# Shorter tail for the last expert tile: down projection reordered, final PSUM evacuation shared by ScalarE and VectorE

A Trainium2 kernel in raw Bass, reviewed for correctness before it was run.

## The reference

~~~python
import numpy as np
import jax
import jax.numpy as jnp
def _softmax(x, axis=-1):
    return jax.nn.softmax(x, axis=axis)
def _gelu(x):
    return jax.nn.gelu(x, approximate=True)
def _silu(x):
    return jax.nn.silu(x)
def _sigmoid(x):
    return jax.nn.sigmoid(x)
def _layernorm(x, axis=-1, eps=1e-05):
    m = jnp.mean(x, axis=axis, keepdims=True)
    v = jnp.var(x, axis=axis, keepdims=True)
    return (x - m) / jnp.sqrt(v + eps)
def _scatter_add(tgt, idx, src, axis=0):
    return tgt.at[idx].add(src)
def _segment_sum(src, seg, n):
    return jax.ops.segment_sum(src, seg, n)
kernel_name = 'mk_xattn_ffn_d1_seqx_r4_e65c50'
def setup_inputs(seed: int=0):
    np.random.seed(seed)
    _w = jnp.asarray
    def _rec_inputs():
        import jax
        import jax.numpy as jnp
        _rk = jax.random.key(seed)
        x = -0.000125 + 0.9999 * jax.random.normal(jax.random.fold_in(_rk, 1), (4, 512, 512), jnp.float32)
        _lenS = 512 - jax.random.randint(jax.random.fold_in(_rk, 7), (4,), 0, max(1, 512 // 4) + 1, jnp.int32)
        _lenS2 = 512 - jax.random.randint(jax.random.fold_in(_rk, 8), (4,), 0, max(1, 512 // 4) + 1, jnp.int32)
        fside_BxS2xS2_0 = -3.05549e-07 + 0.0199987 * jax.random.normal(jax.random.fold_in(_rk, 11), (4, 512, 512), jnp.float32)
        _ctx_1024P = jax.random.normal(jax.random.fold_in(_rk, 12), (4, 16, 256), jnp.float32)
        _ctx_1024c = jax.random.dirichlet(jax.random.fold_in(_rk, 512), 0.3 * jnp.ones((16,), jnp.float32), (4, 512))
        _ctx_1024t = jnp.einsum('bsk,bkd->bsd', _ctx_1024c, _ctx_1024P)
        _ctx_1024t = _ctx_1024t * jax.lax.rsqrt(jnp.mean(jnp.square(_ctx_1024t)) + 1e-12) * 0.953939
        ctx_1024 = 6.82029e-06 + 0.0200006 * (_ctx_1024t + 0.3 * jax.random.normal(jax.random.fold_in(_rk, 612), (4, 512, 256), jnp.float32))
        return (x, fside_BxS2xS2_0, ctx_1024)
    x, fside_BxS2xS2_0, ctx_1024 = _rec_inputs()
    def _L0_xattn_setup():
        import jax, jax.numpy as jnp
        import numpy as np
        EPS = 1e-06
        QMAX = 127.0
        def _smooth_quant_linear(x, w):
            amax_x = jnp.max(jnp.abs(x), axis=0)
            amax_w = jnp.max(jnp.abs(w), axis=0)
            s = jnp.sqrt(jnp.maximum(amax_x, EPS) / jnp.maximum(amax_w, EPS))
            s = jnp.maximum(s, EPS)
            xs = x / s
            ws = w * s
            x_scale = jnp.maximum(jnp.max(jnp.abs(xs), axis=-1, keepdims=True), EPS) / QMAX
            w_scale = jnp.maximum(jnp.max(jnp.abs(ws), axis=-1, keepdims=True), EPS) / QMAX
            x_q = jnp.clip(jnp.round(xs / x_scale), -QMAX, QMAX)
            w_q = jnp.clip(jnp.round(ws / w_scale), -QMAX, QMAX)
            return x_q @ w_q.T * x_scale * w_scale.T
        def _expert_forward(xe, guw, dw):
            h = _smooth_quant_linear(xe, guw)
            gate, up = jnp.split(h, 2, axis=-1)
            a = jax.nn.silu(gate) * up
            return _smooth_quant_linear(a, dw)
        key = jax.random.key(seed)
        k1, k2, k3 = jax.random.split(key, 3)
        E, T, D, I = (8, 512, 512, 256)
        x = jax.random.normal(k1, (E, T, D), dtype=jnp.float32)
        gate_up_weight = jax.random.normal(k2, (E, 2 * I, D), dtype=jnp.float32) * 0.02
        down_weight = jax.random.normal(k3, (E, D, I), dtype=jnp.float32) * 0.02
        return {'x': x, 'gate_up_weight': gate_up_weight, 'down_weight': down_weight}
    _L0_xattn_all = _L0_xattn_setup()
    _L0_xattn_in = {k: v for k, v in _L0_xattn_all.items() if k in ()}
    del _L0_xattn_all
    def _L0_ffn_setup():
        import jax, jax.numpy as jnp
        import numpy as np
        NUM_EXPERTS = 8
        EXPERTS_PER_TOK = 2
        key = jax.random.key(seed)
        k1, k2, k3, k4, k5 = jax.random.split(key, 5)
        B, T, D, F, E = (4, 256, 512, 256, NUM_EXPERTS)
        return {'x': jax.random.normal(k1, (B, T, D), dtype=jnp.float32), 'router_w': jax.random.normal(k2, (D, E), dtype=jnp.float32) * 0.02, 'gate_proj': jax.random.normal(k3, (E, D, F), dtype=jnp.float32) * 0.02, 'up_proj': jax.random.normal(k4, (E, D, F), dtype=jnp.float32) * 0.02, 'down_proj': jax.random.normal(k5, (E, F, D), dtype=jnp.float32) * 0.02}
    _L0_ffn_all = _L0_ffn_setup()
    _L0_ffn_in = {k: v for k, v in _L0_ffn_all.items() if k in ('router_w', 'gate_proj', 'up_proj', 'down_proj')}
    del _L0_ffn_all
    return {'x': x, 'fside_BxS2xS2_0': fside_BxS2xS2_0, 'ctx_1024': ctx_1024, 'L0_ffn_router_w': _L0_ffn_in['router_w'], 'L0_ffn_gate_proj': _L0_ffn_in['gate_proj'], 'L0_ffn_up_proj': _L0_ffn_in['up_proj'], 'L0_ffn_down_proj': _L0_ffn_in['down_proj']}
def reference(x, fside_BxS2xS2_0, ctx_1024, L0_ffn_router_w, L0_ffn_gate_proj, L0_ffn_up_proj, L0_ffn_down_proj):
    import jax
    import jax.numpy as jnp
    def _L0_xattn_ref(x, gate_up_weight, down_weight):
        import jax, jax.numpy as jnp
        import numpy as np
        EPS = 1e-06
        QMAX = 127.0
        def _smooth_quant_linear(x, w):
            amax_x = jnp.max(jnp.abs(x), axis=0)
            amax_w = jnp.max(jnp.abs(w), axis=0)
            s = jnp.sqrt(jnp.maximum(amax_x, EPS) / jnp.maximum(amax_w, EPS))
            s = jnp.maximum(s, EPS)
            xs = x / s
            ws = w * s
            x_scale = jnp.maximum(jnp.max(jnp.abs(xs), axis=-1, keepdims=True), EPS) / QMAX
            w_scale = jnp.maximum(jnp.max(jnp.abs(ws), axis=-1, keepdims=True), EPS) / QMAX
            x_q = jnp.clip(jnp.round(xs / x_scale), -QMAX, QMAX)
            w_q = jnp.clip(jnp.round(ws / w_scale), -QMAX, QMAX)
            return x_q @ w_q.T * x_scale * w_scale.T
        def _expert_forward(xe, guw, dw):
            h = _smooth_quant_linear(xe, guw)
            gate, up = jnp.split(h, 2, axis=-1)
            a = jax.nn.silu(gate) * up
            return _smooth_quant_linear(a, dw)
        return jax.vmap(_expert_forward)(x, gate_up_weight, down_weight)
    def _L0_ffn_ref(x, router_w, gate_proj, up_proj, down_proj):
        import jax, jax.numpy as jnp
        import numpy as np
        NUM_EXPERTS = 8
        EXPERTS_PER_TOK = 2
        E, K = (NUM_EXPERTS, EXPERTS_PER_TOK)
        scores = jnp.einsum('btd,de->bte', x, router_w).astype(jnp.float32)
        routing_weights, routing_idx = jax.lax.top_k(jax.nn.softmax(scores, axis=-1), K)
        routing_weights = (routing_weights / jnp.sum(routing_weights, axis=-1, keepdims=True)).astype(x.dtype)
        onehot = jax.nn.one_hot(routing_idx, E, dtype=x.dtype)
        dispatch_mask = jnp.sum(onehot, axis=2)
        combine_weights = jnp.einsum('btke,btk->bte', onehot, routing_weights)
        dispatched = x[:, :, None, :] * dispatch_mask[..., None]
        gate = jnp.einsum('bted,edf->btef', dispatched, gate_proj)
        up = jnp.einsum('bted,edf->btef', dispatched, up_proj)
        act = jax.nn.silu(gate) * up
        expert_out = jnp.einsum('btef,efd->bted', act, down_proj)
        return jnp.einsum('bted,bte->btd', expert_out, combine_weights)
    x = x + _L0_xattn_ref(_layernorm(x, axis=-1), fside_BxS2xS2_0, ctx_1024)
    x = x + _L0_ffn_ref(_layernorm(x, axis=-1), L0_ffn_router_w, L0_ffn_gate_proj, L0_ffn_up_proj, L0_ffn_down_proj)
    return x
_drawn_inputs = setup_inputs
def setup_inputs(seed=0):
    import zlib
    import numpy as np
    out = dict(_drawn_inputs(seed))
    spreads = {}
    factors = {}
    for name, (base, spread) in spreads.items():
        noise = np.random.default_rng([zlib.crc32(name.encode()), seed]).standard_normal(out[name].shape)
        drawn = base * np.exp(spread * noise) if base else spread * noise
        out[name] = jnp.asarray(drawn.astype(out[name].dtype))
    for name, factor in factors.items():
        out[name] = (out[name] * factor).astype(out[name].dtype)
    return out
~~~

## The kernel before

This version passed the check below.

Parts that the change does not touch are left out, as marked.

~~~python
from contextlib import ExitStack
from functools import partial
import concourse.bass as bass
from concourse import mybir
F32 = mybir.dt.float32
F16 = mybir.dt.float16
BF16 = mybir.dt.bfloat16
I32 = mybir.dt.int32
ALU = mybir.AluOpType
ACT = mybir.ActivationFunctionType
AX = mybir.AxisListType
P = 128
LN_EPS = 1e-5
EPS = 1e-6
QMAX = 127.0
ROUND = 12582912.0
X_SCALE = 256.0
A_SCALE = 16.0
C_SCALE = 1024.0
LEAST = 1e30
def in_order(text):
    return [(entry.rsplit(" ", 1)[0], int(entry.rsplit(" ", 1)[1])) for entry in text.split(", ")]
EARLY = 9
FIRST = 11
SP_ORDER = in_order(
# ... lines 26 to 32 left out
POOL_ORDER = in_order(
# ... lines 34 to 41 left out
DVE_ORDER = in_order(
# ... lines 43 to 54 left out
ACT_ORDER = in_order(
# ... lines 56 to 70 left out
PE_ORDER = in_order(
# ... lines 72 to 87 left out
X_ON_VECTOR = 1
FILLERS = {
# ... lines 90 to 93 left out
class Signals:
    def __init__(self, nc, ctx):
        self.nc, self.ctx, self.made = nc, ctx, {}
    def __call__(self, name):
        if name not in self.made:
            self.made[name] = self.ctx.enter_context(self.nc.semaphore(name))
        return self.made[name]
class Ring:
    def __init__(self, order, banks, filled, taken, uses, every_other=()):
        self.banks, self.filled, self.taken, self.first = banks, filled, taken, {}
        n = 0
        for stage, b in order:
            if stage in uses or (stage, b % 2) in every_other:
                self.first[stage, b] = n
                n += uses.get(stage, 1)
    def before(self, stage, u, b):
        return self.first[stage, b] + u
    def bank(self, n):
        return self.banks[n % len(self.banks)]
    def fill(self, pe, stage, u, b):
        n = self.before(stage, u, b)
        if n >= len(self.banks):
            pe.wait_ge(self.taken, n - len(self.banks) + 1)
        return self.bank(n)
    def empty(self, eng, stage, u, b):
        n = self.before(stage, u, b)
        eng.wait_ge(self.filled, n + 1)
        return self.bank(n)
    def emptied(self, eng, stage, u, b):
        eng.wait_ge(self.taken, self.before(stage, u, b) + 1)
    def done(self, eng, stage, u, b):
        eng.wait_ge(self.filled, self.before(stage, u, b) + 1)
def upto(b, per_batch, j=None):
    return b * per_batch + (per_batch if j is None else j + 1)
def block_kernel(nc, x, w1, w2, router_w, gate_w, up_w, down_w, out):
    B, T, D = x.shape
    O1 = w1.shape[1]
    I = w2.shape[2]
    E, _, F = gate_w.shape
    J = T // P
    C = D // P
    IC = I // P
    FC = F // P
    NT = B * J
    N = B * T
    TOPK = 2
    TILES = (N * TOPK + E * (P - 1)) // P
    K = TOPK
    SLOTS = P // E
    MOST = TILES - EARLY
    GROUPS = [(0, 1), (2,), (3,)]
    group_of = {b: g for g, members in enumerate(GROUPS) for b in members}
    PHASES = ([(0, 0, EARLY, GROUPS[0])] if EARLY else []) + [(len(GROUPS) - 1, EARLY, MOST, range(B))]
    assert O1 == T == D and 2 * I == O1 and C * F == FC * D and E * SLOTS == P and SLOTS * P >= N
    assert EARLY * P <= len(GROUPS[0]) * T * TOPK - E * (P - 1) + P - 1 and B * J == NT and (K + 1) * P <= 512
    tokens_dram = nc.dram_tensor("tokens", (N + P, D), F32).ap()
    with ExitStack() as ctx:
        def sb(name, shape, dt):
            return ctx.enter_context(nc.sbuf_tensor(name, shape, dt))
        def ps(name):
            return ctx.enter_context(nc.psum_tensor(name, [P, 2, 512], F32))
        sem = Signals(nc, ctx)
        TOKEN_ROWS = 3
        WIDE = 8
# ... lines 158 to 224 left out
        def tmp(name, shape, dt):
            return part1.enter_context(nc.sbuf_tensor(name, shape, dt))
# ... lines 227 to 255 left out
        with ExitStack() as inputs:
            x_in = inputs.enter_context(nc.sbuf_tensor("x_in", [P, J, D], F32))
# ... lines 258 to 283 left out
        first_late = pool_order.index(("gather", EARLY))
        waiting = [stage for stage in pool_order[first_late + 1:] if stage[0] == "scatter"]
        pool_order = [stage for stage in pool_order if stage not in waiting] + [("gather", EARLY + n) for n in range(1, J)]
        to_scatter = waiting + [("scatter", i) for i in range(EARLY, TILES)]
        act_order.append(("x high", FIRST))
        dve_order.append(("x low", FIRST))
        for i in range(EARLY, TILES):
            if i + J < TILES:
                pool_order.append(("gather", i + J))
            for _ in range(2 if to_scatter[0] not in waiting and i % 3 == 0 else 1):
                if to_scatter and to_scatter[0][1] <= i:
                    pool_order.append(to_scatter.pop(0))
        for i in range(FIRST, TILES):
            act_order.append(("take y", i - 2))
            if i + 1 < TILES:
                pe_order.append(("x low", i + 1))
                act_order.append(("x high", i + 1))
                dve_order.append(("x low", i + 1))
            pe_order += [("up first", i), ("a low", i - 1), ("up rest", i), ("take y", i - 1)]
            act_order += [("a high", i - 1), ("gate", i)]
            dve_order += [("a low", i - 1), ("up", i)]
        act_order += [("take y", TILES - 2), ("a high", TILES - 1), ("take y", TILES - 1)]
        dve_order.append(("a low", TILES - 1))
        pe_order += [("a low", TILES - 1), ("take y", TILES - 1)]
        ring_t = Ring(pe_order, banks(bank_t), sem("t_filled"), sem("t_taken"),
                      {"w1 columns": C, "x columns": C, "w2 columns": IC, "a columns": IC, "x low": 1})
        ring_x = Ring(pe_order, [bank_r[:, 0]], sem("x_row_filled"), sem("x_row_taken"),
                      {"rows 1": 1, "rows 2": 1, "w2 scale row": 1, "place": 1}, [("a low", 0)])
        ring_w = Ring(pe_order, [bank_r[:, 1]], sem("w_row_filled"), sem("w_row_taken"),
                      {"rows 1": 1, "rows 2": 1, "w1 scale row": 1, "sort": 1, "indices": 1}, [("a low", 1)])
        ring_q = Ring(pe_order, banks(bank_q), sem("q_filled"), sem("q_taken"),
                      {"x transposed": C, "w1 transposed": C, "a transposed": IC, "w2 transposed": IC,
                       "tokens": 2, "scores": 1, "take y": 1})
        ring_h = Ring(pe_order, banks(bank_h), sem("h_filled"), sem("h_taken"), {"product 1": J, "product 2": J, "up first": 1})
        ring_a = (ring_x, ring_w)
        def xg(i):
            return rows_of_stage[:, i % 3] if i < EARLY else w1_in[:, (i - EARLY) % J, 0:D]
        def xg_before(i):
            if i < EARLY:
                return i - 3 if i >= 3 else None
            return i - J if i >= EARLY + J else None
        def gathered(i):
            return sem(f"early_gathered{i % 3}") if i < EARLY else sem(f"gathered{(i - EARLY) % J}")
        def times_gathered(i):
            return i // 3 + 1 if i < EARLY else (i - EARLY) // J + 1
        IN_STAGE = 6 if EARLY else 0
        def y(i):
# ... lines 331 to 333 left out
            return h[:, n] if n < J else xn[:, n - J, 0:D]
        def y_before(i):
            if i < IN_STAGE:
                return i - 3 if i >= 3 else None
            return i - 2 * J if i >= IN_STAGE + 2 * J else None
        NUMBERS = 4 + B + 1 + len(PHASES) + 4 + 2
# ... lines 340 to 348 left out
        def _(sp):
# ... lines 350 to 356 left out
            def load_w1(b):
# ... lines 358 to 360 left out
                else:
                    for n in range(2):
                        half = slice(n * D // 2, (n + 1) * D // 2)
                        sp.dma_start(w1_in[:, :, half], w1_dram[b][:, :, half]).then_inc(sem(f"w1_half{n}"), 16)
            def load_w2(b):
                if b > 0:
# ... lines 367 to 394 left out
            if EARLY:
                sp.wait_ge(sem("added"), 16 * EARLY)
            sp.sem_inc(sem("landed"), 1)
            for i in range(EARLY, TILES):
# ... lines 399 to 402 left out
        def _(pool):
# ... lines 404 to 453 left out
            def deviation(which, b):
# ... lines 455 to 457 left out
                if which == 1 and b > 1:
                    pool.wait_ge(sem("gap_ready"), group_of[b - 2] + 1)
                pool.tensor_scalar(r, v[:, :, 1], LN_EPS, None, ALU.add).then_inc(done, 1)
                pool.tensor_scalar(s, v[:, :, 0], -1.0, None, ALU.mult).then_inc(done, 1)
                pool.wait_ge(done, upto(b, 3, 1))
                pool.tensor_tensor(r, r, power[:, 0, 0:J], ALU.pow).then_inc(done, 1)
                pool.wait_ge(done, upto(b, 3, 2))
                pool.tensor_tensor(s, s, r, ALU.mult).then_inc(sem(f"shift{which}"), 1)
            def root(which, b):
                q, s = ratio[which][:, b % 2], smooth[which][:, b % 2, 1]
                done = sem(f"root{which}")
                pool.wait_ge(sem(f"w_clamped{which}"), upto(b, 2))
                pool.wait_ge(sem(f"x_clamped{which}"), upto(b, 1))
                pool.tensor_tensor(q, q, clamped[which][:, b % 2, 0], ALU.mult).then_inc(done, 1)
                pool.wait_ge(done, upto(b, 3, 0))
                pool.tensor_tensor(s, q, power[:, 1, 0:chunks[which]], ALU.pow).then_inc(done, 1)
                pool.wait_ge(done, upto(b, 3, 1))
                pool.tensor_scalar(s, s, EPS, None, ALU.max).then_inc(done, 1)
            def smooth_w1(b):
                ring_w.emptied(pool, "rows 1", 0, b)
                for j in range(0, J, J // 2):
                    rows = w1_in[:, j:j + J // 2, 0:D]
                    pool.tensor_tensor(rows, rows, spread(row_s1[:], [P, J // 2, D], 1), ALU.mult).then_inc(sem("ws_ready"), 1)
            def smooth_w2(b):
                ring_w.emptied(pool, "rows 2", 0, b)
                pool.tensor_tensor(w2_in[:, :, 0:I], w2_in[:, :, 0:I], spread(row_s2[:], [P, J, I], 1), ALU.mult).then_inc(sem("ds_ready"), 1)
            def gate_times_up(b):
                if b > 0:
                    ring_q.done(pool, "a transposed", IC - 1, b - 1)
                for j in range(0, J, 2):
                    pool.wait_ge(sem("silu_done"), upto(b, J // 2, j // 2))
                    pool.tensor_tensor(av[:, j:j + 2, 0:I], h[:, j:j + 2, 0:I], h[:, j:j + 2, I:2 * I], ALU.mult).then_inc(sem("a_ready"), 1)
            def gap_of(g):
                m = len(GROUPS[g])
# ... lines 492 to 495 left out
                pool.wait_ge(sem("shift1"), GROUPS[g][-1] + 1)
                pool.tensor_tensor(gap[:, 0:m], gap[:, 0:m], rstd[:, first:first + m, 1], ALU.mult).then_inc(sem("gap_ready"), 1)
            def residual(b):
                pool.wait_ge(sem("x_again"), 16 * upto(b, 1))
# ... lines 500 to 514 left out
                    ring_t.done(pool, "x low", 0, before)
                rows = tokens_dram[0:T * len(GROUPS[0])] if i < EARLY else tokens_dram
                pool.indirect_dma_start(out=xg(i), out_offset=None, in_=rows,
                                        in_offset=bass.IndirectOffsetOnAxis(ap=gather_at[:, i:i + 1], axis=0)
                                        ).then_inc(gathered(i), 16)
            def scatter(i):
                phase = phase_of[i]
                if i == PHASES[phase][1]:
                    for b in PHASES[phase][3]:
                        pool.wait_ge(sem(f"x1_stored{b}"), 16)
                    pool.wait_ge(sem("scatter_ready"), phase + 1)
                if i < EARLY:
                    if i > 0:
                        pool.wait_ge(sem("added"), 16 * i)
                    landing = sem("added")
                else:
                    before = pool.value_load(scatter_after[0:1, i:i + 1], min_val=1, max_val=MOST)
                    pool.wait_ge(sem("landed"), before)
                    hold(pool, i)
                    landing = sem(f"added{(i - EARLY) % (2 * J)}")
                ring_q.emptied(pool, "take y", 0, i)
                pool.indirect_dma_start(out=out, out_offset=bass.IndirectOffsetOnAxis(ap=scatter_at[:, i:i + 1], axis=0),
                                        in_=y(i), in_offset=None, compute_op=ALU.add).then_inc(landing, 16)
            in_turn(pool_order, {"gather": gather, "scatter": scatter, "deviation 1": partial(deviation, 0), "deviation 2": partial(deviation, 1),
                                 "root 1": partial(root, 0), "root 2": partial(root, 1), "smooth w1": smooth_w1,
                                 "smooth w2": smooth_w2, "gate times up": gate_times_up, "residual": residual, "gap": gap_of, "low": low})
        @block.vector
        def _(dve):
            def centre(_):
                dve.wait_ge(sem("means"), 1)
                dve.tensor_tensor(rwc[:], rw[:], spread(bank_h[:, 1, 0:E], [P, C, E], 1), ALU.subtract).then_inc(sem("centred"), 1)
            def moments(which, src, b):
                st, m = stats[:, b % 2, which], mv[:, b % 2, which]
                for j in range(J):
                    if which == 0 and b == 0:
                        dve.wait_ge(sem(f"x_piece{j}"), 16)
                    elif which == 0 and j == 0:
                        dve.wait_ge(sem("x_in"), 16 * b)
                    elif which == 1:
                        dve.wait_ge(sem("x1_ready"), upto(b, J, j))
                    dve.bn_stats(st[:, j], src[:, j]).then_inc(sem(f"stats{which}"), 1)
                dve.wait_ge(sem(f"stats{which}"), upto(b, J))
                dve.tensor_copy(hold_v[:], st[:, 0, 0:1])
# ... lines 558 to 561 left out
            def column_max(stage, which, side, b):
# ... lines 563 to 565 left out
                for c in range(n):
                    bank = ring_t.empty(dve, stage, c, b)
                    dve.tensor_reduce(amax[which][:, b % 2, side, c, 0:1], bank, AX.X, ALU.max,
                                      apply_absolute_value=True).then_inc(ring_t.taken, 1)
                ring_t.emptied(dve, stage, n - 1, b)
                return dve.tensor_reduce(clamped[which][:, b % 2, side], amax[which][:, b % 2, side], AX.X, ALU.max)
# ... lines 572 to 581 left out
            def row_scales(which, side, src, ready, cuts, b):
# ... lines 583 to 588 left out
                dve.wait_ge(done, upto(b, cuts + 1, cuts - 1))
                dve.tensor_reduce(s, m, AX.X, ALU.mult).then_inc(done, 1)
                dve.wait_ge(done, upto(b, cuts + 1))
                dve.reciprocal(inv[:, b % 2, which, side], s).then_inc(sem(f"inv{which}{side}"), 1)
            def smooth_x(b):
                row = ring_x.empty(dve, "rows 1", 0, b)
                for j in range(0, J, J // 2):
                    rows = xn[:, j:j + J // 2, 0:D]
                    dve.tensor_tensor(rows, rows, spread(row, [P, J // 2, D], 1), ALU.mult).then_inc(sem("xs_ready"), 1)
                dve.wait_ge(sem("xs_ready"), upto(b, 2))
                dve.sem_inc(ring_x.taken, 1)
            def smooth_a(b):
                row = ring_x.empty(dve, "rows 2", 0, b)
                dve.tensor_tensor(av[:, :, 0:I], av[:, :, 0:I], spread(row[:, 0:I], [P, J, I], 1), ALU.mult).then_inc(sem("as_ready"), 1)
                dve.wait_ge(sem("as_ready"), upto(b, 1))
                dve.sem_inc(ring_x.taken, 1)
            def take_transposed(b):
                if b > 0:
                    ring_h.done(dve, "product 1", J - 1, b - 1)
                for c in range(C):
                    bank = ring_q.empty(dve, "x transposed", c, b)
                    dve.tensor_scalar(xqT[:, c], bank, -ROUND, None, ALU.add).then_inc(ring_q.taken, 1)
            def product1(b):
                ring_w.emptied(dve, "w1 scale row", 0, b)
                if b > 0:
                    dve.wait_ge(sem("a_ready"), upto(b - 1, J // 2))
                for j in range(J):
                    bank = ring_h.empty(dve, "product 1", j, b)
                    dve.scalar_tensor_tensor(out=h[:, j], in0=bank, scalar=scale[:, b % 2, 0, 0, j:j + 1], in1=row_w1[:],
                                             op0=ALU.mult, op1=ALU.mult).then_inc(ring_h.taken, 1)
            def product2(b):
                ring_x.emptied(dve, "w2 scale row", 0, b)
                if b > 0:
                    dve.wait_ge(sem(f"tokens_stored{b - 1}"), 16)
                for j in range(J):
                    bank = ring_h.empty(dve, "product 2", j, b)
                    dve.scalar_tensor_tensor(out=xn2[:, j], in0=bank, scalar=scale[:, b % 2, 1, 0, j:j + 1], in1=row_w2[:],
                                             op0=ALU.mult, op1=ALU.mult).then_inc(ring_h.taken, 1)
            steps = [0]
            def then(ins):
# ... lines 629 to 631 left out
            def members(g):
                return len(GROUPS[g]), slice(GROUPS[g][0] * J, (GROUPS[g][-1] + 1) * J)
            def choose(g):
                m, chunk = members(g)
                shape = [P, m, J, E]
# ... lines 637 to 658 left out
            def after_sort(step):
# ... lines 660 to 662 left out
                else:
                    dve.wait_ge(sem("sorted"), step + 1 - g)
            def place(g):
                m, chunk = members(g)
                rank = ring_x.empty(dve, "place", 0, g)
# ... lines 668 to 677 left out
                dve.scalar_tensor_tensor(out=place_of[:, 0, 0:m], in0=place_of[:, 1, 0:m], scalar=-float(P), in1=pos,
                                         op0=ALU.mult, op1=ALU.add).then_inc(ring_x.taken, 1)
                ring_x.emptied(dve, "place", 0, g)
                for n, b in enumerate(GROUPS[g]):
                    for k in range(K):
# ... lines 683 to 695 left out
                        for half in range(2):
# ... lines 697 to 700 left out
                            else:
                                ins.then_inc(sem("packed"), 1)
            def add_to_table(g):
                bank = ring_w.empty(dve, "sort", 0, g)
                part = bank[:, 0:3 * P].rearrange("p (v l) -> p v l", v=3)
                if g == 0:
                    ins = dve.tensor_copy(table[:], part)
                else:
# ... lines 709 to 711 left out
                    ins = dve.tensor_tensor(table[:], part, table[:], ALU.add)
                ins.then_inc(ring_w.taken, 1)
            def list_tiles(phase):
                group, start, n, _ = PHASES[phase]
                final = phase == len(PHASES) - 1
# ... lines 717 to 736 left out
                dve.tensor_scalar(tile_onehot[:, start:start + n], tile_number[:, start:start + n], tile_at[:], valid[:, 1:2],
                                  ALU.is_equal, ALU.mult).then_inc(sem("tiles_listed"), 1)
            def tiles_done(phase):
                then(dve.tensor_tensor(before_e[:], spread(tiles_of[:, 0], [P, E, E], 1), no_later[:], ALU.mult))
                then(dve.tensor_reduce(ends[:], before_e[:], AX.X, ALU.add))
# ... lines 742 to 744 left out
            def indices(phase):
                _, start, n, _ = PHASES[phase]
                cols = slice(start, start + n)
                bank = ring_w.empty(dve, "indices", 0, phase)
                dve.tensor_copy(sorted_out[:, :, cols], bank[:, 0:5 * n].rearrange("p (v t) -> p v t", v=5)).then_inc(ring_w.taken, 1)
                ring_w.emptied(dve, "indices", 0, phase)
                token = sorted_out[:, 0, cols]
                then(dve.scalar_tensor_tensor(out=unused[:, cols], in0=token, scalar=0.0, in1=pad_row[:, cols], op0=ALU.is_equal,
                                              op1=ALU.mult))
                then(dve.scalar_tensor_tensor(out=row_of_slot[:, cols], in0=token, scalar=-1.0, in1=unused[:, cols], op0=ALU.add,
                                              op1=ALU.add))
                dve.tensor_scalar(gather_at[:, cols], row_of_slot[:, cols], float(N), None, ALU.min).then_inc(sem("gather_ready"), 1)
                dve.tensor_copy(expert_at[:, cols], sorted_out[:, 3, cols]).then_inc(sem("experts_known"), 1)
                then(dve.tensor_copy(scatter_at[:, cols], row_of_slot[:, cols]))
                dve.tensor_scalar(scatter_after[:, cols], sorted_out[:, 4, cols], 1.0, None,
                                  ALU.add).then_inc(sem("scatter_ready"), 1)
                then(dve.tensor_tensor(weight_sum[:, cols], sorted_out[:, 1, cols], sorted_out[:, 2, cols], ALU.add))
                dve.tensor_scalar(slot_weight[:, cols], weight_sum[:, cols], 1.0 / (C_SCALE * A_SCALE), None,
                                  ALU.mult).then_inc(sem("weights_ready"), 1)
            def x_low(i):
                bank = ring_t.bank(ring_t.before("x low", 0, i))
                dve.wait_ge(sem("x_high"), i + 1)
                if i >= 2:
                    ring_h.done(dve, "up first", 0, i - 2)
                dve.scalar_tensor_tensor(out=xT[i % 2][:, 1].rearrange("p c t -> p (c t)"), in0=bank, scalar=X_SCALE,
                                         in1=xT[i % 2][:, 0].rearrange("p c t -> p (c t)"), op0=ALU.mult,
                                         op1=ALU.subtract).then_inc(ring_t.taken, 1)
            def up(i):
                bank = ring_h.bank(ring_h.before("up first", 0, i))
                dve.wait_ge(sem("gate_done"), i + 1)
                dve.scalar_tensor_tensor(out=gated[i % 2][:], in0=bank[:, F:2 * F], scalar=A_SCALE / X_SCALE,
                                         in1=gated[i % 2][:], op0=ALU.mult, op1=ALU.mult).then_inc(ring_h.taken, 1)
            def a_low(i):
                ring = ring_a[i % 2]
                bank = ring.bank(ring.before("a low", 0, i))
                dve.wait_ge(sem("a_high"), i + 1)
                if i >= 2:
                    ring_q.done(dve, "take y", 0, i - 2)
                dve.tensor_tensor(aT[i % 2][:, 1].rearrange("p c t -> p (c t)"), bank[:, 0:F],
                                  aT[i % 2][:, 0].rearrange("p c t -> p (c t)"), ALU.subtract).then_inc(ring.taken, 1)
            in_turn(dve_order,
                    {"centre": centre, "choose": choose, "place": place, "table": add_to_table, "list": list_tiles, **({"done": tiles_done} if EARLY else {}),
                     "indices": indices, "x low": x_low, "up": up, "a low": a_low,
                     "moments 1": partial(moments, 0, x_in), "moments 2": partial(moments, 1, x1),
                     "w1 columns": partial(weight_columns, "w1 columns", 0), "w2 columns": partial(weight_columns, "w2 columns", 1),
                     "x columns": partial(row_columns, "x columns", 0), "a columns": partial(row_columns, "a columns", 1),
                     "x transposed": take_transposed, "smoothing 1": partial(smoothing, 0), "smoothing 2": partial(smoothing, 1),
                     "smooth x": smooth_x, "smooth a": smooth_a,
                     "x scales": partial(row_scales, 0, 0, xn, sem("xs_ready"), 2),
                     "w1 scales": partial(row_scales, 0, 1, w1_in, sem("ws_ready"), 2),
                     "a scales": partial(row_scales, 1, 0, av, sem("as_ready"), 1),
                     "w2 scales": partial(row_scales, 1, 1, w2_in, sem("ds_ready"), 1),
                     "product 1": product1, "product 2": product2})
        @block.scalar
        def _(act):
            for j in range(1, J, 2):
                act.dma_start(x_in[:, j], x_dram[0][:, j]).then_inc(sem(f"x_piece{j}"), 16)
            act.dma_start(rw[:], router_w.rearrange("(c p) e -> p c e", p=P)).then_inc(sem("router_in"), 16)
            def normalise(which, src, dst, done, b):
                act.wait_ge(sem(f"shift{which}"), upto(b, 1))
                for j in range(J):
                    act.activation(dst[:, j, 0:D], src[:, j], ACT.Identity, bias=shift[:, b % 2, which, j:j + 1],
                                   scale=rstd[:, b % 2, which, j:j + 1]).then_inc(done, 1)
# ... lines 808 to 813 left out
            def take_row(ring, stage, b, dst):
                bank = ring.empty(act, stage, 0, b)
                act.activation(dst, bank[:, 0:dst.shape[1]], ACT.Copy).then_inc(ring.taken, 1)
            def smoothing_row(stage, users, per_batch, dst, b):
                if b > 0:
# ... lines 819 to 830 left out
            def take_transposed(stage, dst, product, b):
# ... lines 832 to 835 left out
                for c in range(dst.shape[1]):
                    bank = ring_q.empty(act, stage, c, b)
                    act.activation(dst[:, c], bank, ACT.Identity, bias=-ROUND).then_inc(ring_q.taken, 1)
            def high(k):
                hi, _ = parts(k)
                act.wait_ge(sem(f"stage_in{k % 3}"), 16 * (k // 3 + 1))
# ... lines 842 to 846 left out
            def take_tokens(pair):
                for j in range(2):
# ... lines 849 to 851 left out
                    bank = ring_q.empty(act, "tokens", j, pair)
                    act.activation(x1T[:, n % TOKEN_ROWS], bank, ACT.Copy).then_inc(ring_q.taken, 1)
            def take_scores(pair):
                bank = ring_q.empty(act, "scores", 0, pair)
                act.activation(scores[:, 2 * pair:2 * pair + 2], bank[:, 0:2 * WIDE * E].rearrange("p (j w e) -> p j w e", j=2, e=E)[:, :, 0],
                               ACT.Copy).then_inc(ring_q.taken, 1)
            def weigh(g):
                m = len(GROUPS[g])
# ... lines 860 to 875 left out
            def gate(i):
                bank = ring_h.empty(act, "up first", 0, i)
                if i >= 2:
                    ring_a[i % 2].done(act, "a low", 0, i - 2)
                act.activation(gated[i % 2][:], bank[:, 0:F], ACT.Silu, scale=1.0 / X_SCALE).then_inc(sem("gate_done"), 1)
            def a_high(i):
                bank = ring_a[i % 2].empty(act, "a low", 0, i)
                if i >= 2:
                    ring_q.done(act, "take y", 0, i - 2)
                act.activation(aT[i % 2][:, 0].rearrange("p c t -> p (c t)"), bank[:, 0:F], ACT.Copy).then_inc(sem("a_high"), 1)
            def take_y(i):
                if i == PHASES[phase_of[i]][1]:
                    act.wait_ge(sem("weights_ready"), phase_of[i] + 1)
                if i == IN_STAGE:
                    act.wait_ge(sem("a_ready"), upto(B - 1, J // 2))
                before = y_before(i)
                if before is not None:
                    if before < EARLY:
                        act.wait_ge(sem("added"), 16 * (before + 1))
                    else:
                        act.wait_ge(sem("landed"), before - EARLY + 2)
                bank = ring_q.empty(act, "take y", 0, i)
                act.activation(y(i), bank, ACT.Identity, scale=slot_weight[:, i:i + 1]).then_inc(ring_q.taken, 1)
            in_turn(act_order,
                    {"normalise 1": normalise1, "normalise 2": normalise2,
                     "rows 1": partial(smoothing_row, "rows 1", "ws_ready", 2, row_s1[:]),
                     "rows 2": partial(smoothing_row, "rows 2", "ds_ready", 1, row_s2[:]),
                     "x up": partial(scale_up, 0, 0, xn, sem("xq_up")), "w1 up": partial(scale_up, 0, 1, w1_in, sem("wq_up")),
                     "a up": partial(scale_up, 1, 0, av, sem("aq_up")), "w2 up": partial(scale_up, 1, 1, w2_in, sem("dq_up")),
                     "x transposed": partial(take_transposed, "x transposed", xqT, "product 1"),
                     "w1 transposed": partial(take_transposed, "w1 transposed", wqT, "product 1"),
                     "a transposed": partial(take_transposed, "a transposed", aqT, "product 2"),
                     "w2 transposed": partial(take_transposed, "w2 transposed", dqT, "product 2"),
                     "w1 scale row": partial(scale_row, ring_w, "w1 scale row", "product 1", row_w1[:]),
                     "w2 scale row": partial(scale_row, ring_x, "w2 scale row", "product 2", row_w2[:]),
                     "silu": silu, "tokens": take_tokens, "scores": take_scores, "high": high,
                     "weigh": weigh, "x high": x_high, "gate": gate, "a high": a_high, "take y": take_y})
        @block.tensor
        def _(pe):
            pe.wait_ge(sem("constants"), 5)
            pe.wait_ge(sem("numbers"), 3)
            pe.wait_ge(sem("nothing_made"), 1)
            def column_means(_):
                pe.wait_ge(sem("mean_made"), 1)
# ... lines 920 to 990 left out
            def rank(g):
# ... lines 992 to 1006 left out
                ins.then_inc(ring_x.filled, 1)
            def sort(part, g):
                steps = K * len(GROUPS[g])
                bank = ring_w.fill(pe, "sort", 0, g) if part == 0 else ring_w.bank(ring_w.before("sort", 0, g))
                for n in range(steps - 1) if part == 0 else (steps - 1,):
# ... lines 1012 to 1019 left out
                    for j in range(J):
                        ins = pe.matmul(bank[:, 0:3 * P].rearrange("p (v l) -> p v l", v=3), onehot[:, n % K, 1, j // 2, :, j % 2],
                                        packed[:, :, j // 2, :, j % 2],
                                        start=(n == 0 and j == 0), stop=(n == steps - 1 and j == J - 1))
                    ins.then_inc(sem("sorted") if n < steps - 1 else ring_w.filled, 1)
            def compact(phase):
                group, start, n, _ = PHASES[phase]
# ... lines 1027 to 1036 left out
            def transpose_x(i):
# ... lines 1038 to 1044 left out
                ins.then_inc(ring_t.filled, 1)
            def gate_up(half, i):
                n = ring_h.before("up first", 0, i)
                if half == 0:
                    ring_t.emptied(pe, "x low", 0, i)
                    if i == 0:
                        pe.wait_ge(sem("lo_done"), 3 * E)
                    bank = ring_h.fill(pe, "up first", 0, i)
                bank = ring_h.bank(n)
                for c in range(half * C // 2, (half + 1) * C // 2):
                    cols = bass.ds(experts[i] * (C * 2 * F) + c * 2 * F, 2 * F)
                    for m, (part, rhs) in enumerate(((0, gu_hi_at), (0, gu_lo_at), (1, gu_hi_at))):
                        ins = pe.matmul(bank, xT[i % 2][:, part, c], rhs[:, cols], start=(c == 0 and m == 0),
                                        stop=(c == C - 1 and m == 2))
                if half == 1:
                    ins.then_inc(ring_h.filled, 1)
            def transpose_a(i):
                ring = ring_a[i % 2]
                ring_h.emptied(pe, "up first", 0, i)
                bank = ring.fill(pe, "a low", 0, i)
                for c in range(FC):
                    ins = pe.transpose(bank[:, c * P:(c + 1) * P], gated[i % 2][:, c * P:(c + 1) * P], identf[:])
                ins.then_inc(ring.filled, 1)
            def down(i):
                ring_a[i % 2].emptied(pe, "a low", 0, i)
                bank = ring_q.fill(pe, "take y", 0, i)
                for c in range(FC):
                    cols = bass.ds(experts[i] * (FC * D) + c * D, D)
                    for n, (part, rhs) in enumerate(((0, dn_hi_at), (0, dn_lo_at), (1, dn_hi_at))):
                        ins = pe.matmul(bank, aT[i % 2][:, part, c], rhs[:, cols], start=(c == 0 and n == 0),
                                        stop=(c == FC - 1 and n == 2))
                ins.then_inc(ring_q.filled, 1)
            in_turn(pe_order,
                    {"means": column_means, "w1 columns": w1_columns,
                     "x columns": partial(transposed, ring_t, "x columns", xn, C, sem("xn_ready"), J),
                     "w2 columns": partial(transposed, ring_t, "w2 columns", w2_in, IC, sem("w2_in"), 16),
                     "a columns": partial(transposed, ring_t, "a columns", av, IC, sem("a_ready"), J // 2),
                     "x transposed": partial(transposed, ring_q, "x transposed", xn, C, sem("xq_up"), 1),
                     "w1 transposed": partial(transposed, ring_q, "w1 transposed", w1_in, C, sem("wq_up"), 1),
                     "a transposed": partial(transposed, ring_q, "a transposed", av, IC, sem("aq_up"), 1),
                     "w2 transposed": partial(transposed, ring_q, "w2 transposed", w2_in, IC, sem("dq_up"), 1),
                     "rows 1": partial(smoothing_rows, "rows 1", 0), "rows 2": partial(smoothing_rows, "rows 2", 1),
                     "w1 scale row": partial(scale_row, ring_w, "w1 scale row", 0),
                     "w2 scale row": partial(scale_row, ring_x, "w2 scale row", 1),
                     "product 1": partial(product, "product 1", xqT, wqT, ("x transposed", "w1 transposed")),
                     "product 2": partial(product, "product 2", aqT, dqT, ("a transposed", "w2 transposed")),
                     "tokens": tokens, "scores": router,
                     "place": rank, "sort": partial(sort, 0), "table": partial(sort, 1), "indices": compact, "x low": transpose_x,
                     "up first": partial(gate_up, 0), "up rest": partial(gate_up, 1), "a low": transpose_a, "take y": down})
        part1.close()
_INS = ["x", "fside_BxS2xS2_0", "ctx_1024", "L0_ffn_router_w", "L0_ffn_gate_proj", "L0_ffn_up_proj", "L0_ffn_down_proj"]
def kernel(**inputs):
# ... lines 1097 to 1101 left out
    for name in _INS:
        a = np.ascontiguousarray(inputs[name])
        arrays[f"in_{name}"] = a
        args.append(nc.dram_tensor(f"in_{name}", a.shape, mybir.dt.from_np(a.dtype), kind="ExternalInput").ap())
    B, T, D = arrays["in_x"].shape
    E = arrays["in_L0_ffn_router_w"].shape[1]
    tiles = (B * T * 2 + E * (P - 1)) // P
    args.append(nc.dram_tensor("out", (B * T + (tiles + 1) * P, D), F32, kind="ExternalOutput").ap())
# ... lines 1110 to 1113 left out
~~~

## The change

The change shortens the end of the kernel, where the last tile's down projection, evacuation and scatter run with nothing behind them to hide their latency. `down` now issues the two products that need only the high part of `aT` as soon as `a_high` is signalled, and waits for the low part only before the third product. ScalarE does the last `a high` before the previous tile's `take y`. The last tile's result is evacuated in two column halves, one on ScalarE and one on VectorE, and the last scatter waits for both.

~~~diff
--- before.py
+++ after.py
@@ -301,10 +301,10 @@
                 dve_order.append(("x low", i + 1))
             pe_order += [("up first", i), ("a low", i - 1), ("up rest", i), ("take y", i - 1)]
             act_order += [("a high", i - 1), ("gate", i)]
             dve_order += [("a low", i - 1), ("up", i)]
-        act_order += [("take y", TILES - 2), ("a high", TILES - 1), ("take y", TILES - 1)]
-        dve_order.append(("a low", TILES - 1))
+        act_order += [("a high", TILES - 1), ("take y", TILES - 2), ("take y", TILES - 1)]
+        dve_order += [("a low", TILES - 1), ("take half", TILES - 1)]
         pe_order += [("a low", TILES - 1), ("take y", TILES - 1)]
         ring_t = Ring(pe_order, banks(bank_t), sem("t_filled"), sem("t_taken"),
                       {"w1 columns": C, "x columns": C, "w2 columns": IC, "a columns": IC, "x low": 1})
         ring_x = Ring(pe_order, [bank_r[:, 0]], sem("x_row_filled"), sem("x_row_taken"),
@@ -532,8 +532,10 @@
                     pool.wait_ge(sem("landed"), before)
                     hold(pool, i)
                     landing = sem(f"added{(i - EARLY) % (2 * J)}")
                 ring_q.emptied(pool, "take y", 0, i)
+                if i == TILES - 1:
+                    pool.wait_ge(ring_q.taken, ring_q.before("take y", 0, i) + 2)
                 pool.indirect_dma_start(out=out, out_offset=bass.IndirectOffsetOnAxis(ap=scatter_at[:, i:i + 1], axis=0),
                                         in_=y(i), in_offset=None, compute_op=ALU.add).then_inc(landing, 16)
             in_turn(pool_order, {"gather": gather, "scatter": scatter, "deviation 1": partial(deviation, 0), "deviation 2": partial(deviation, 1),
                                  "root 1": partial(root, 0), "root 2": partial(root, 1), "smooth w1": smooth_w1,
@@ -781,10 +783,14 @@
                 if i >= 2:
                     ring_q.done(dve, "take y", 0, i - 2)
                 dve.tensor_tensor(aT[i % 2][:, 1].rearrange("p c t -> p (c t)"), bank[:, 0:F],
                                   aT[i % 2][:, 0].rearrange("p c t -> p (c t)"), ALU.subtract).then_inc(ring.taken, 1)
+            def take_half(i):
+                dve.wait_ge(sem("landed"), y_before(i) - EARLY + 2)
+                bank = ring_q.empty(dve, "take y", 0, i)
+                dve.tensor_scalar(y(i)[:, D // 2:D], bank[:, D // 2:D], slot_weight[:, i:i + 1], None, ALU.mult).then_inc(ring_q.taken, 1)
             in_turn(dve_order,
-                    {"centre": centre, "choose": choose, "place": place, "table": add_to_table, "list": list_tiles, **({"done": tiles_done} if EARLY else {}),
+                    {"take half": take_half, "centre": centre, "choose": choose, "place": place, "table": add_to_table, "list": list_tiles, **({"done": tiles_done} if EARLY else {}),
                      "indices": indices, "x low": x_low, "up": up, "a low": a_low,
                      "moments 1": partial(moments, 0, x_in), "moments 2": partial(moments, 1, x1),
                      "w1 columns": partial(weight_columns, "w1 columns", 0), "w2 columns": partial(weight_columns, "w2 columns", 1),
                      "x columns": partial(row_columns, "x columns", 0), "a columns": partial(row_columns, "a columns", 1),
@@ -894,9 +900,10 @@
                         act.wait_ge(sem("added"), 16 * (before + 1))
                     else:
                         act.wait_ge(sem("landed"), before - EARLY + 2)
                 bank = ring_q.empty(act, "take y", 0, i)
-                act.activation(y(i), bank, ACT.Identity, scale=slot_weight[:, i:i + 1]).then_inc(ring_q.taken, 1)
+                n = D // 2 if i == TILES - 1 else D
+                act.activation(y(i)[:, 0:n], bank[:, 0:n], ACT.Identity, scale=slot_weight[:, i:i + 1]).then_inc(ring_q.taken, 1)
             in_turn(act_order,
                     {"normalise 1": normalise1, "normalise 2": normalise2,
                      "rows 1": partial(smoothing_row, "rows 1", "ws_ready", 2, row_s1[:]),
                      "rows 2": partial(smoothing_row, "rows 2", "ds_ready", 1, row_s2[:]),
@@ -1065,13 +1072,15 @@
                 for c in range(FC):
                     ins = pe.transpose(bank[:, c * P:(c + 1) * P], gated[i % 2][:, c * P:(c + 1) * P], identf[:])
                 ins.then_inc(ring.filled, 1)
             def down(i):
-                ring_a[i % 2].emptied(pe, "a low", 0, i)
+                pe.wait_ge(sem("a_high"), i + 1)
                 bank = ring_q.fill(pe, "take y", 0, i)
-                for c in range(FC):
-                    cols = bass.ds(experts[i] * (FC * D) + c * D, D)
-                    for n, (part, rhs) in enumerate(((0, dn_hi_at), (0, dn_lo_at), (1, dn_hi_at))):
+                for n, (part, rhs) in enumerate(((0, dn_hi_at), (0, dn_lo_at), (1, dn_hi_at))):
+                    if part == 1:
+                        ring_a[i % 2].emptied(pe, "a low", 0, i)
+                    for c in range(FC):
+                        cols = bass.ds(experts[i] * (FC * D) + c * D, D)
                         ins = pe.matmul(bank, aT[i % 2][:, part, c], rhs[:, cols], start=(c == 0 and n == 0),
                                         stop=(c == FC - 1 and n == 2))
                 ins.then_inc(ring_q.filled, 1)
             in_turn(pe_order,
~~~

## The check

The check is the build for the chip, then a run in the instruction-level simulator with its race detector on. The run must end, and the outputs must be finite and agree with the reference within bounds. The ways it can end:

A. it passes
B. a data race: two accesses to the same memory (SBUF, PSUM or DRAM) that nothing orders, a PSUM bank conflict among them
C. a semaphore race: a wait that different increments can meet, or an increment or clear that is not ordered with a wait and can change what the wait sees
D. deadlock or hang: instructions wait on each other for ever, whether the build finds the cycle, the simulator stops, or the run times out
E. NaN or inf turns up in an output or on the way
F. wrong values: finite, but they differ from the reference by more than the check allows
G. a read of memory that was never written or still holds another tile's data, or an access out of bounds
H. the build refuses the kernel: no space, an operand or instruction that the hardware rules do not allow, or a check of the builder such as low-precision accumulation
I. the chip stops the program with an error

## The review, before the run

Sizes first: B=4, T=D=512, E=8 and J=4 give TILES=39, EARLY=9 and MOST=30. The last tile is 38. Let n be `ring_q.before("take y", 0, 38)`, so tile 37 is use n-1 and tile 36 is use n-2.

**`ring_q.taken`, least trusted.** Until now every `take y` added one to this semaphore from ScalarE, in program order. The count was therefore also an identity: a count of n meant that tile 37 had been taken. `take_half` adds a second incrementer with `.then_inc(ring_q.taken, 1)` on VectorE.

What orders that increment after ScalarE's increment for tile 37?
- `take_half(38)` waits for `ring_q.filled`, so for `down(38)`.
- `down(38)` waits for `a_high` ≥ 39, for the low part, and in `fill` for `taken` ≥ n-1, which is tile 36 only (two banks).
- The tail of `act_order` is now `("a high", 38), ("take y", 37), ("take y", 38)`. In the old order `take y 37` preceded `a high 38`, so the chain through `a_high` would have covered it. Now it does not.
- The `landed` wait covers scatter 30 only.

So `take y 37` on ScalarE and `take half 38` on VectorE are unordered. Starting from n-1, either one raises the count to n. `scatter(37)` waits through `ring_q.emptied(pool, "take y", 0, 37)`, which is `taken` ≥ n. VectorE's increment can release it while ScalarE is still writing `y(37)`. In likely timing ScalarE wins, because `down(38)` still has six matmuls to run, so values may come out right. The wait is still ambiguous.

The added wait for `before + 2` protects only scatter 38. Its first wait, ≥ n+1, is ambiguous too; n+2 is the full total, so the scatter itself starts only after both halves.

**PSUM bank of tile 38.** ScalarE reads `bank[:, 0:256]` and VectorE reads `bank[:, 256:512]`, both released by the same `filled` count. One bank is 512 fp32, so this is one bank and the same partitions. The Trainium skill's PSUM page says that two engines on one bank and quadrant collide, read against read included. Elsewhere (`up`, `a_low`, `x_low`) VectorE waits for ScalarE's signal before it reads the shared bank. Here nothing does. This is a second candidate, if the detector counts two reads.

**Checked and found safe.**
- `down`: `start` is only at n=0, c=0 and `stop` only at n=2, c=FC-1. All six products are still issued, and only fp32 summation order changes.
- `aT[:, 0]`: covered by `pe.wait_ge(sem("a_high"), i + 1)`. ScalarE increments it once per tile, in order.
- `aT[:, 1]`: `ring_a[i % 2].emptied` comes before the only part that reads it.
- Reuse of `aT`: both writers still wait for `ring_q.done(..., i - 2)`, which follows the last matmul.
- `y(38)`: `y_before` is 30, so the wait is `landed` ≥ 23. SP starts at 1 and adds one per late tile, so 23 means scatter 30 has landed. The halves are disjoint columns.
- `slot_weight`: VectorE does not wait for `weights_ready` itself. ScalarE did, in an earlier `take_y`, and `a_high` carries that order to `a_low(38)` on VectorE.
- `tensor_scalar` with a `[P, 1]` fp32 scalar, fp32 PSUM in and SBUF out is legal.
- Deadlock: `a high 38` needs `transpose_a(38)`, which needs `up(38)`. PE's earlier `down(37)` needs only tile 35 taken, and `down(38)` needs tile 36, both earlier in ScalarE's order. The total n+2 is reached.
- No later ring use is upset by the extra count, since tile 38 is the last use.

The strongest objection is the wait of scatter 37: two unordered increments can meet it.

Chances: A 0.20, B 0.25, C 0.50, D 0.01, E 0.005, F 0.015, G 0.01, H 0.005, I 0.005.

Forecast: C.

## The result

The version failed with a semaphore race.

~~~text
SemaphoreRace: DVE (I-2291) increments semaphore 107:q_taken from 110 to 111 and is not ordered after Pool (I-1162)'s wait for it >= 110, which can be met by Activation (I-3162) (incremented it to 110) and also by this update: on hardware the wait may pass after either.
~~~

## The repair

A later version passed the same check. Against the failing version:

~~~diff
--- before.py
+++ after.py
@@ -297,19 +297,19 @@
             act_order.append(("take y", i - 2))
             if i + 1 < TILES:
                 pe_order.append(("x low", i + 1))
                 act_order.append(("x high", i + 1))
                 dve_order.append(("x low", i + 1))
             pe_order += [("up first", i), ("a low", i - 1), ("up rest", i), ("take y", i - 1)]
             act_order += [("a high", i - 1), ("gate", i)]
             dve_order += [("a low", i - 1), ("up", i)]
         act_order += [("a high", TILES - 1), ("take y", TILES - 2), ("take y", TILES - 1)]
-        dve_order += [("a low", TILES - 1), ("take half", TILES - 1)]
+        dve_order.append(("a low", TILES - 1))
         pe_order += [("a low", TILES - 1), ("take y", TILES - 1)]
         ring_t = Ring(pe_order, banks(bank_t), sem("t_filled"), sem("t_taken"),
                       {"w1 columns": C, "x columns": C, "w2 columns": IC, "a columns": IC, "x low": 1})
         ring_x = Ring(pe_order, [bank_r[:, 0]], sem("x_row_filled"), sem("x_row_taken"),
                       {"rows 1": 1, "rows 2": 1, "w2 scale row": 1, "place": 1}, [("a low", 0)])
         ring_w = Ring(pe_order, [bank_r[:, 1]], sem("w_row_filled"), sem("w_row_taken"),
                       {"rows 1": 1, "rows 2": 1, "w1 scale row": 1, "sort": 1, "indices": 1}, [("a low", 1)])
         ring_q = Ring(pe_order, banks(bank_q), sem("q_filled"), sem("q_taken"),
                       {"x transposed": C, "w1 transposed": C, "a transposed": IC, "w2 transposed": IC,
@@ -527,20 +527,18 @@
                     if i > 0:
                         pool.wait_ge(sem("added"), 16 * i)
                     landing = sem("added")
                 else:
                     before = pool.value_load(scatter_after[0:1, i:i + 1], min_val=1, max_val=MOST)
                     pool.wait_ge(sem("landed"), before)
                     hold(pool, i)
                     landing = sem(f"added{(i - EARLY) % (2 * J)}")
                 ring_q.emptied(pool, "take y", 0, i)
-                if i == TILES - 1:
-                    pool.wait_ge(ring_q.taken, ring_q.before("take y", 0, i) + 2)
                 pool.indirect_dma_start(out=out, out_offset=bass.IndirectOffsetOnAxis(ap=scatter_at[:, i:i + 1], axis=0),
                                         in_=y(i), in_offset=None, compute_op=ALU.add).then_inc(landing, 16)
             in_turn(pool_order, {"gather": gather, "scatter": scatter, "deviation 1": partial(deviation, 0), "deviation 2": partial(deviation, 1),
                                  "root 1": partial(root, 0), "root 2": partial(root, 1), "smooth w1": smooth_w1,
                                  "smooth w2": smooth_w2, "gate times up": gate_times_up, "residual": residual, "gap": gap_of, "low": low})
         @block.vector
         def _(dve):
             def centre(_):
                 dve.wait_ge(sem("means"), 1)
@@ -778,24 +776,20 @@
                                          in1=gated[i % 2][:], op0=ALU.mult, op1=ALU.mult).then_inc(ring_h.taken, 1)
             def a_low(i):
                 ring = ring_a[i % 2]
                 bank = ring.bank(ring.before("a low", 0, i))
                 dve.wait_ge(sem("a_high"), i + 1)
                 if i >= 2:
                     ring_q.done(dve, "take y", 0, i - 2)
                 dve.tensor_tensor(aT[i % 2][:, 1].rearrange("p c t -> p (c t)"), bank[:, 0:F],
                                   aT[i % 2][:, 0].rearrange("p c t -> p (c t)"), ALU.subtract).then_inc(ring.taken, 1)
-            def take_half(i):
-                dve.wait_ge(sem("landed"), y_before(i) - EARLY + 2)
-                bank = ring_q.empty(dve, "take y", 0, i)
-                dve.tensor_scalar(y(i)[:, D // 2:D], bank[:, D // 2:D], slot_weight[:, i:i + 1], None, ALU.mult).then_inc(ring_q.taken, 1)
             in_turn(dve_order,
-                    {"take half": take_half, "centre": centre, "choose": choose, "place": place, "table": add_to_table, "list": list_tiles, **({"done": tiles_done} if EARLY else {}),
+                    {"centre": centre, "choose": choose, "place": place, "table": add_to_table, "list": list_tiles, **({"done": tiles_done} if EARLY else {}),
                      "indices": indices, "x low": x_low, "up": up, "a low": a_low,
                      "moments 1": partial(moments, 0, x_in), "moments 2": partial(moments, 1, x1),
                      "w1 columns": partial(weight_columns, "w1 columns", 0), "w2 columns": partial(weight_columns, "w2 columns", 1),
                      "x columns": partial(row_columns, "x columns", 0), "a columns": partial(row_columns, "a columns", 1),
                      "x transposed": take_transposed, "smoothing 1": partial(smoothing, 0), "smoothing 2": partial(smoothing, 1),
                      "smooth x": smooth_x, "smooth a": smooth_a,
                      "x scales": partial(row_scales, 0, 0, xn, sem("xs_ready"), 2),
                      "w1 scales": partial(row_scales, 0, 1, w1_in, sem("ws_ready"), 2),
                      "a scales": partial(row_scales, 1, 0, av, sem("as_ready"), 1),
@@ -895,20 +889,19 @@
                 if i == IN_STAGE:
                     act.wait_ge(sem("a_ready"), upto(B - 1, J // 2))
                 before = y_before(i)
                 if before is not None:
                     if before < EARLY:
                         act.wait_ge(sem("added"), 16 * (before + 1))
                     else:
                         act.wait_ge(sem("landed"), before - EARLY + 2)
                 bank = ring_q.empty(act, "take y", 0, i)
-                n = D // 2 if i == TILES - 1 else D
-                act.activation(y(i)[:, 0:n], bank[:, 0:n], ACT.Identity, scale=slot_weight[:, i:i + 1]).then_inc(ring_q.taken, 1)
+                act.activation(y(i), bank, ACT.Identity, scale=slot_weight[:, i:i + 1]).then_inc(ring_q.taken, 1)
             in_turn(act_order,
                     {"normalise 1": normalise1, "normalise 2": normalise2,
                      "rows 1": partial(smoothing_row, "rows 1", "ws_ready", 2, row_s1[:]),
                      "rows 2": partial(smoothing_row, "rows 2", "ds_ready", 1, row_s2[:]),
                      "x up": partial(scale_up, 0, 0, xn, sem("xq_up")), "w1 up": partial(scale_up, 0, 1, w1_in, sem("wq_up")),
                      "a up": partial(scale_up, 1, 0, av, sem("aq_up")), "w2 up": partial(scale_up, 1, 1, w2_in, sem("dq_up")),
                      "x transposed": partial(take_transposed, "x transposed", xqT, "product 1"),
                      "w1 transposed": partial(take_transposed, "w1 transposed", wqT, "product 1"),
                      "a transposed": partial(take_transposed, "a transposed", aqT, "product 2"),
~~~

## Which parts matter

Each of these was run through the same check:

- the repair without its part at lines 904 to 905 (from `n = D // 2 if i == TILES - 1 else D`) of the failing version: passed the check
- only the part of the repair at lines 306 to 306 (from `dve_order += [("a low", TILES - 1), ("take half", TILES - 1)]`) of the failing version: was refused by the build ("AssertionError:  /   line 1119, in kernel: block_kernel(nc, *args) /   line 543, in block_kernel: @block.vector")
- only the part of the repair at lines 787 to 792 (from `def take_half(i):`) of the failing version: was refused by the build ("AssertionError:  /   line 1115, in kernel: block_kernel(nc, *args) /   line 543, in block_kernel: @block.vector")
- the repair without its part at lines 306 to 306 (from `dve_order += [("a low", TILES - 1), ("take half", TILES - 1)]`) of the failing version: was refused by the build ("AssertionError:  /   line 1112, in kernel: block_kernel(nc, *args) /   line 541, in block_kernel: @block.vector")
- the repair without its part at lines 536 to 537 (from `if i == TILES - 1:`) of the failing version: deadlocked ("DeadlockException: Deadlock detected! / simulate(): machine quiescent with 5 timeline(s) still parked — deadlock: /   core 0 I-1178: parked on SemWait { wait: SyncWait { sync_type: semaphore, id: 107, ant_name: Some("q_taken"), wait_mode: sem_ge_imm, wait_value: Some(112), wait_reg: None }, receive_overhead_ns: 8 }")
- the repair without its part at lines 787 to 792 (from `def take_half(i):`) of the failing version: was refused by the build ("AssertionError:  /   line 1116, in kernel: block_kernel(nc, *args) /   line 541, in block_kernel: @block.vector")

## Why

**The fault.** `ring_q.taken` (`q_taken`) is a bare count, and its waits use it to identify a tile. While ScalarE alone evacuated the last "take y" uses, counts came in program order. A given count then meant that one particular tile had been taken. `take_half` adds a VectorE increment among those uses with `.then_inc(ring_q.taken, 1)`; VectorE's existing increments, in its `take_transposed`, belong to the "x transposed" uses.

**The numbers.** `TILES` is (2048·2 + 8·127) // 128 = 39, so the last tile is 38. In the run that deadlocked, the wait left at `ring_q.before("take y", 0, i) + 2` parks at 112. So `before` is 110 for tile 38. `pe_order` ends with "take y" 37 then 38, so `before` is 109 for tile 37, and its scatter waits through `ring_q.emptied` for 110. That is the Pool wait in the message.

Two increments can take the count from 109 to 110:
- ScalarE's `take_y(37)`, which did so in this run;
- VectorE's `take_half(38)`, which here went from 110 to 111.

**Why nothing orders them.** `take_half(38)` follows `a_low(38)`, the `landed` wait and `down(38)`. `down(38)` waits for `a_high`, for the low part and for a free bank. None of these implies `take_y(37)`, because the new `act_order` tail puts `("a high", TILES - 1)` ahead of `("take y", TILES - 2)`. In the old order, `a_high` would have carried ScalarE's increment for tile 37 across to VectorE.

The added wait for +2 guards only the scatter of tile 38. It comes too late in the Pool stream to help the scatter of tile 37.

**The repair.** It removes VectorE's increment: the `("take half", TILES - 1)` step together with `take_half` and its dictionary entry. Every late increment of `q_taken` is ScalarE's again, so the count identifies a tile once more. This is a cure. It gives up the split evacuation.

**What the partial runs decide.**
- The step and its handler must leave together. Removing or keeping just one of them is refused by an assertion of the build.
- The +2 wait must go with them. With it kept, only 111 increments exist, and Pool parks in its last scatter on 112, which nobody can supply. This is a consequence of removing the increment, not part of the race.
- Restoring ScalarE's full width at `n = D // 2 if i == TILES - 1 else D` has no part in the race. The version without that restoration passed. It still leaves columns 256 to 511 of `y(38)` not written for this tile. A likely reason is that 39 is a worst-case tile count, so tile 38 may hold only padding for these inputs. No run shows that.

The passing version keeps both the reordered `down` and the swapped `act_order`. Neither is a fault by itself. For this race, the swap matters only together with VectorE's increment.

**Not settled.** Putting back the old `act_order` tail while keeping `take_half` is not run. The first wait of scatter 38, for 111, could then still be met before both halves are done, and whether the checker would object is unknown. A separate semaphore for VectorE's half is not run either. ScalarE and VectorE also read the same PSUM bank of tile 38 unordered. The reported error says nothing about that, and the repair removes it as well.

## On a chip

Yes, in principle. VectorE's increment could release the scatter of tile 37 while ScalarE is still writing `y(37)`, and a partial tile could be added to `out`; in the run shown ScalarE came first, so the harm depends on timing, and this rests on the code and the tool message. Separately, the Trainium skill's PSUM page says two engines reading one bank and quadrant at the same time collide and mostly get wrong data, which the two halves of tile 38 would risk.

## The review in hindsight

The review forecast C and named the wait that the tool reported. Two steps decided it. It asked "What orders that increment after ScalarE's increment for tile 37?" and then followed each of VectorE's predecessors back to ScalarE. It also saw that the new `act_order` tail had removed the one chain, through `a_high`, that would have covered it. It recognised that the +2 wait protects only the last scatter, and it expected ScalarE to win in likely timing, which the message confirms.

It kept n as a symbol. The value 110 comes only from the tool messages, because lines that set the earlier uses are left out. The PSUM bank candidate was neither confirmed nor refuted by the result. No real flaw shows.

## What to carry to other kernels

When a second engine starts incrementing a counting semaphore, check every wait on that semaphore that the new increment can help to meet, including waits for earlier items, and not only the wait for the item that was split. For each value, list the increments that can be the one that reaches it; if two can, nothing orders them and the value does not need both, the count no longer says whose work is done. A reordering that is harmless by itself can remove the chain that would have ordered the two. When an increment is taken out, revisit every wait that counted on it, or the program can park on a value that is never reached.
